# A change to a kernel

A Trainium2 kernel in raw Bass. Each change is traced through the code before it is run; then its result is given, and at the end why.

## The inputs

From the reference program:

~~~python
kernel_name = 'mk_gnn_ffn_d2_gnn_r16_6e0166'
~~~

The reference program's inputs, by name, type and shape:

~~~text
x: float32 [6250, 256]
src: int32 [100000]
dst: int32 [100000]
edge_attr_64: float32 [100000, 64]
edge_weight: float32 [100000]
L0_gnn_w_self: float32 [256, 256]
L0_gnn_w_neigh: float32 [256, 256]
L0_ffn_sW1: float32 [256, 256]
L0_ffn_sb1: float32 [256]
L0_ffn_sW2: float32 [256, 128]
L0_ffn_sb2: float32 [128]
L0_ffn_sW3: float32 [128, 256]
L0_ffn_sb3: float32 [256]
L0_ffn_eW1: float32 [4, 256, 128]
L0_ffn_eb1: float32 [4, 128]
L0_ffn_eW2: float32 [4, 128, 64]
L0_ffn_eb2: float32 [4, 64]
L0_ffn_eW3: float32 [4, 64, 256]
L0_ffn_eb3: float32 [4, 256]
L0_ffn_gW: float32 [256, 4]
L0_ffn_gb: float32 [4]
L1_gnn_u: float32 [64, 128]
L1_gnn_W1: float32 [448, 512]
L1_gnn_b1: float32 [512]
L1_gnn_W2: float32 [512, 256]
L1_gnn_b2: float32 [256]
L1_ffn_Wg: float32 [8, 256]
L1_ffn_bg: float32 [8]
L1_ffn_W1: float32 [8, 1024, 256]
L1_ffn_b1: float32 [8, 1024]
L1_ffn_W2: float32 [8, 256, 1024]
L1_ffn_b2: float32 [8, 256]
~~~

## The kernel

This version passes the check below. Parts that the changes do not touch are left out, as marked.

~~~python
import concourse.bass as bass
from concourse import mybir
from contextlib import ExitStack
P = 128
D = 256
N = 6250
NT = -(-N // P)
NP = NT * P
G = 7
NG = NT // G
E = 100000
RUN = 4
NC = -(-E // (P * RUN)) * RUN
EP = NC * P
PAD_KEY = NP
NB = NT + 1
RUNS = NC // RUN
SLOTS = 7
ITS = RUNS // SLOTS
assert ITS * SLOTS == RUNS
QC = 112
QJ = NC // QC
# ... lines 23 to 26 left out
assert QC * QJ == NC
# ... lines 28 to 30 left out
IJ = -(-NI4 // P)
AHEAD = 4
# ... lines 33 to 35 left out
assert NI4 % 8 == 0 and FIRST % 8 == 0
assert COUNT_ITS * SLOTS + 1 == NT + 1
assert COUNT_ITS * SLOTS + NT + 1 - SLOTS <= FIRST
assert RANKS * (NI4 - FIRST) // 8 >= NT + 1
EA = 64
ER = EA + 2
RING = 8
NX = 8
HX = 1024
NBLK = (2 * NP + NX * (P - 1)) // P
NBLK += NBLK % 2
SPARE = NBLK + 2 - 2 * NP // P
CAP = NP + P
ED = D + 1 + NX
assert NG % 2 == 1
LN_EPS = 1e-5
ROWS = 25
HALF_N = P * ROWS
f32 = mybir.dt.float32
i32 = mybir.dt.int32
bf16 = mybir.dt.bfloat16
ALU = mybir.AluOpType
ACT = mybir.ActivationFunctionType
AX = mybir.AxisListType
ds = bass.ds
class Chain:
    def __init__(self, engine, sem, base=0):
        self.engine, self.sem, self.base, self.n = engine, sem, base, 0
    def add(self, instruction):
        self.n += 1
        instruction.then_inc(self.sem, 1)
    def sync(self):
        self.engine.wait_ge(self.sem, self.base + self.n)
def wide(v, n):
    return v[:, :].unsqueeze(2).to_broadcast([P, G, n])
DENSE0_OWN = 59
XN_PARTS = (range(0, 4), range(4, G))
# ... lines 73 to 79 stand in the diff
        return (scope or ctx).enter_context(nc.sbuf_tensor(name, shape, dt))
    def sem(name):
        return ctx.enter_context(nc.semaphore(name))
    def dram(name, shape, dt=f32):
        return nc.dram_tensor(name, shape, dt, kind="Internal").ap()
    with ctx:
        xn_d = dram("xn_rows", [NP, D])
        edges_d = dram("sorted_edges", [EP, ER])
        item_d = dram("item_rows", [2, NI4 + P], i32)
        xd_d = dram("dispatched", [NX * CAP + SPARE * P, ED])
        hx_d = dram("hidden_parts", [NG * P, 4 * G * P])
        sum_d = dram("summed_rows", [NP + P, D])
        psum = ctx.enter_context(nc.psum_tensor("psum", [P, 8, 512], f32))
        ident = sb("ident", [P, P])
        iota_r = sb("iota_r", [P, P])
        upper = sb("upper", [P, P])
        ones = sb("ones", [P, P])
        xr = sb("xr", [P, NT, D])
        rstd = sb("rstd", [P, NT])
        nmr = sb("nmr", [P, NT])
        sd = sb("sd", [P, G])
        eps = sb("eps", [P, 1])
        early = ctx.enter_context(ExitStack())
        pos_i = sb("pos_i", [P, NC], i32, early)
        acc = sb("acc", [P, NB, D], f32, early)
        s_const = sem("constants")
        s_x = [sem(f"x_loaded{g}") for g in range(len(X_PARTS))]
        s_dst = sem("dst_loaded")
        s_src = sem("src_loaded")
        s_own = sem("vector_own")
        s_sgn = sem("source_counts")
        s_var = sem("variance_ready")
        s_sd = sem("deviation_ready")
        s_ln = sem("rstd_ready")
        s_xn = sem("xn_ready")
        s_xst = [sem(f"xn_stored{h}") for h in range(2)]
        s_cum = sem("counts_ready")
        s_off = sem("offsets_in_psum")
        s_cols = sem("source_rows_loaded")
        s_cols2 = sem("edge_rows_loaded")
        s_ef = sem("edge_rows_as_floats")
        s_et = sem("edge_rows_transposed")
        s_ec = sem("edge_columns_ready")
        s_tab = sem("tables_ready")
# ... lines 124 to 131 stand in the diff
            engine.sem_inc(s_turn, 1)
        def normalise(dve, own, x, g, ln, s_var, s_sd, s_rstd):
            nc.vector.memset(ln["nil"][:, 2:3], 0.0)
            for k in range(G):
                own.add(nc.vector.bn_stats(ln["stats"][:, k, :], x[:, ds(g * G + k, 1), :].squeeze(1)))
            own.sync()
            nc.vector.memset(ln["nil"][:, 0:1], 0.0)
            for k in range(G):
                own.add(nc.vector.bn_aggr(ln["mv"][:, k, :], ln["stats"][:, k, :]))
            own.sync()
            nc.vector.memset(ln["nil"][:, 1:2], 0.0).then_inc(s_var, 1)
            dve.wait_ge(s_sd, g + 1)
            own.add(nc.vector.reciprocal(ln["rstd"][:, :], ln["sd"][:, :]))
            own.sync()
            nc.vector.scalar_tensor_tensor(ln["nmr"][:, :], ln["mv"][:, :, 0], -1.0, ln["rstd"][:, :],
                                           ALU.mult, ALU.mult).then_inc(s_rstd, 1)
        def top_two(own, gt, g1, rev, n):
            for v, o, eq, sc, key, src in (("v1", "o1", "eq", "sc", "k1", "g"), ("v2", "o2", "eq2", "sc2", "k2", "g2")):
                if src == "g2":
                    own.add(nc.vector.scalar_tensor_tensor(gt["g2"][:, :, :], gt["o1"][:, :, :], -1e30, gt["g"][:, :, :], ALU.mult, ALU.add))
                    own.sync()
                own.add(nc.vector.tensor_reduce(g1[v][:, :], gt[src][:, :, :], AX.X, ALU.max))
                own.sync()
                own.add(nc.vector.tensor_tensor(gt[eq][:, :, :], gt[src][:, :, :], wide(g1[v], n), ALU.is_equal))
                own.sync()
                own.add(nc.vector.tensor_tensor(gt[sc][:, :, :], gt[eq][:, :, :], rev[:, 0:n].unsqueeze(1).to_broadcast([P, G, n]), ALU.mult))
                own.sync()
                own.add(nc.vector.tensor_reduce(g1[key][:, :], gt[sc][:, :, :], AX.X, ALU.max))
                own.sync()
                own.add(nc.vector.tensor_tensor(gt[o][:, :, :], gt[sc][:, :, :], wide(g1[key], n), ALU.is_equal))
                own.sync()
        def two_weights(own, g1):
            own.add(nc.vector.tensor_scalar(g1["t"][:, :], g1["x"][:, :], 1.0, None, ALU.add))
            own.sync()
# ... lines 166 to 169 left out
        with ExitStack() as ph:
            it_src = sb("it_src", [P, NC], i32, ph)
            dst_c = sb("dst_c", [P, NC], f32, ph)
            w_c = sb("w_c", [P, NC], f32, ph)
# ... lines 174 to 183 left out
            dst_i = sb("dst_i", [P, NC], i32, ph)
            src_i = sb("src_i", [P, NC], i32, ph)
            dst_f = sb("dst_f", [P, NC], f32, ph)
            src_f = sb("src_f", [P, NC], f32, ph)
            junk = sb("junk", [P, NC], f32, ph)
            junk2 = sb("junk2", [P, NC], f32, ph)
# ... lines 190 to 218 left out
            zero = sb("zero", [P, ED], f32, ph)
            kb = sb("kb", [P, NC], f32, ph)
            halves = [j[:, :].bitcast(bf16).rearrange("p (h c) -> p h c", h=2) for j in (junk, junk2)]
            mask, rank, pos = junk, dst_f, sb("pos", [P, NC], f32, ph)
# ... lines 223 to 231 left out
            with nc.Block() as block:
                @block.sync
                def _(sp):
# ... lines 235 to 242 left out
                    for g in range(NG):
                        for h, tiles in enumerate(XN_PARTS):
                            sp.wait_ge(s_xn, g * G + tiles[-1] + 1)
                            first = (g * G + tiles[0]) * P
                            sp.dma_start(xn_d[first:first + len(tiles) * P, :].rearrange("(t p) d -> p t d", p=P),
# ... lines 248 to 250 left out
                    with sp.Fori(0, ITS) as it:
                        for u in range(SLOTS):
                            done = sp.value_load(row_i[0:1, 3, ds(it * SLOTS + u, 1)], min_val=1, max_val=NI4 + RING)
                            sp.wait_ge(s_mm, done)
                            sp.sem_inc(s_free0, 1)
                    sp.wait_ge(s_row, 2)
                    sp.dma_start(item_d.unsqueeze(0), row4_i[:, :, :]).then_inc(s_rst, 16)
                    sp.wait_ge(s_rst, 16)
                @block.gpsimd
                def _(pool):
                    own = Chain(pool, s_const)
                    own.add(pool.memset(ident[:, :], 0.0))
                    own.add(pool.memset(ones[:, :], 1.0))
                    own.add(pool.iota(iota_i[:, :], pattern=[[1, P]], base=0, channel_multiplier=0))
                    own.add(pool.iota(thr_i[:, :], pattern=[[P, NB + 2]], base=0, channel_multiplier=0))
                    own.add(pool.memset(eps[:, :], LN_EPS))
                    own.add(pool.iota(item_i[:, :], pattern=[[P, IJ]], base=0, channel_multiplier=1))
                    own.add(pool.iota(zero[:, D:D + 1].bitcast(i32), pattern=[[0, 1]], base=NP, channel_multiplier=1))
                    own.add(pool.iota(bnum_i[:, :], pattern=[[1, RANKS * (NI4 - FIRST) // RING]], base=0, channel_multiplier=0))
                    own.sync()
                    own.add(pool.affine_select(out=ident[:, :], in_=ident[:, :], compare_op=ALU.not_equal,
                                               fill=1.0, base=0, pattern=[[-1, P]], channel_multiplier=1))
                    own.add(pool.affine_select(out=upper[:, :], in_=ones[:, :], compare_op=ALU.is_gt,
                                               fill=0.0, base=0, pattern=[[1, P]], channel_multiplier=-1))
                    own.add(pool.memset(acc[:, :, :], 0.0))
                    for h in range(2):
                        pool.wait_ge(s_xst[h], 16 * NG)
                    with pool.Fori(0, ITS) as it:
                        for u in range(SLOTS):
                            if u in (0, IDX_PARTS[1]):
                                pool.wait_ge(s_idx, it * 2 + (u > 0) + 1)
                                alone(pool)
                            pool.wait_ge(s_free0, it * SLOTS + u + 1)
                            alone(pool)
                            for c in range(u * RUN, (u + 1) * RUN):
                                pool.indirect_dma_start(
                                    out=rows[:, c, :], out_offset=None, in_=xn_d,
# ... lines 288 to 294 stand in the diff
                    act.dma_start(sum_d[NP:NP + P, :], zero[:, 0:D]).then_inc(s_xdz, 16)
                    def deviation(g):
                        act.wait_ge(s_var, g + 1)
                        nc.scalar.activation(sd[:, :], mv[:, :, 1], ACT.Sqrt, bias=eps[:, :]).then_inc(s_sd, 1)
                    def normalised(g):
                        act.wait_ge(s_ln, g + 1)
                        for h, tiles in enumerate(XN_PARTS):
                            if g > 0:
                                act.wait_ge(s_xst[h], 16 * g)
                            for k in tiles:
                                t = g * G + k
                                nc.scalar.activation(xn_st[:, k, :], xr[:, t, :], ACT.Identity,
                                                     bias=nmr[:, t:t + 1], scale=rstd[:, t:t + 1]).then_inc(s_xn, 1)
                    deviation(0)
                    for g in range(NG - 1):
                        deviation(g + 1)
                        normalised(g)
                    normalised(NG - 1)
                    act.wait_ge(s_ec, 2)
                    def indices(part, first):
                        c0, c1 = IDX_PARTS[part] * RUN, IDX_PARTS[part + 1] * RUN
                        nc.scalar.activation(idx[:, c0:c1], it_src[:, ds(first + c0, c1 - c0)], ACT.Copy).then_inc(s_idx, 1)
                    for part in range(2):
                        indices(part, 0)
                    act.wait_ge(s_sgn, 1)
                    for b in range(HALF_B, NB):
                        act.wait_ge(s_sgn, max(b - HALF_B, 1))
                        nc.scalar.activation(halves[1][:, b % 2, :], dst_f[:, :], ACT.Sign, scale=-1.0, bias=thr_h[:, b:b + 1],
                                             accum_out=cum[:, 0, b + 1:b + 2]).then_inc(s_sgn, 1)
                    def source_count(b):
                        act.wait_ge(s_cnt2, b + 1)
                        alone(act)
                        nc.scalar.activation(junk2[:, :], src_f[:, :], ACT.Sign, scale=-1.0, bias=thr_h[:, ds(b, 1)],
                                             accum_out=cum[:, 1, ds(b + 1, 1)]).then_inc(s_cnt2, 1)
                    act.wait_ge(s_sgn, NB - HALF_B + 1)
                    source_count(0)
                    act.wait_ge(s_ec, 6)
                    def weigh(it, u):
                        act.wait_ge(s_gat[u], it * (16 * RUN) + 16 * RUN)
                        alone(act)
                        for c in range(RUN):
                            row = rows[:, u * RUN + c, :]
                            last = nc.scalar.activation(row, row, ACT.Copy, scale=w_c[:, ds((it * SLOTS + u) * RUN + c, 1)])
                        last.then_inc(s_got, 1)
                    with act.Fori(0, COUNT_ITS) as it:
                        for u in range(SLOTS):
                            weigh(it, u)
                            if u + 1 in IDX_PARTS:
                                indices(IDX_PARTS.index(u + 1) - 1, (it + 1) * (SLOTS * RUN))
                            source_count(it * SLOTS + u + 1)
                    with act.Fori(COUNT_ITS, ITS - 1) as it:
                        for u in range(SLOTS):
                            weigh(it, u)
                            if u + 1 in IDX_PARTS:
                                indices(IDX_PARTS.index(u + 1) - 1, (it + 1) * (SLOTS * RUN))
                    for u in range(SLOTS):
                        weigh(ITS - 1, u)
                    act.wait_ge(s_xdz, 32)
                @block.vector
# ... lines 354 to 361 stand in the diff
                    own.add(nc.vector.tensor_copy(item_f[:, :], item_i[:, :]))
                    own.add(nc.vector.tensor_copy(bnum[:, :], bnum_i[:, :]))
                    own.add(nc.vector.memset(cum[:, :, 0:1], 0.0))
                    own.add(nc.vector.memset(base[:, :], 0.0))
                    own.add(nc.vector.memset(pos[:, :], 0.0))
                    own.add(nc.vector.memset(row_i[:, :, NI4:NI4 + AHEAD], 1))
                    own.add(nc.vector.memset(row4_i[:, :, NI4:NI4 + P], 0))
                    own.add(nc.vector.memset(tile_b0[:, NI4:NI4 + AHEAD], 0.0))
                    own.add(nc.vector.tensor_scalar(thr_h[:, :], thr_i[:, 1:NB + 1], -0.5, None, ALU.add))
                    dve.wait_ge(s_dst, 16)
                    own.add(nc.vector.tensor_copy(dst_f[:, :], dst_i[:, :]))
                    dve.wait_ge(s_cols, 16)
                    nc.vector.tensor_copy(raw_f[:, 0, :, :], raw_i[:, 0, :, :]).then_inc(s_ef, 1)
                    own.sync()
                    dve.sem_inc(s_sgn, 1)
                    def columns(n, to):
                        for h, (j0, j1) in enumerate(COL_PARTS):
                            dve.wait_ge(s_et, 2 * n + h + 1)
                            here = psum[:, 2 * n + h, 0:(j1 - j0) * QC]
                            if n == 0:
                                last = nc.vector.tensor_scalar(to[:, j0 * QC:j1 * QC], here, float(NP - 1), None, ALU.min)
                            else:
                                last = nc.vector.tensor_copy(to[:, j0 * QC:j1 * QC], here)
                            last.then_inc(s_ec, 1)
                    for g in range(NG):
                        for n, (g0, g1) in enumerate(X_PARTS):
                            if g == g0:
                                dve.wait_ge(s_x[n], 16)
                        own.sync()
                        for k in range(G):
                            own.add(nc.vector.bn_stats(stats[:, k, :], xr[:, g * G + k, :]))
                        own.sync()
                        for k in range(G):
                            own.add(nc.vector.bn_aggr(mv[:, k, :], stats[:, k, :]))
# ... lines 396 to 409 left out
                    for b in range(HALF_B):
                        if b >= 2:
                            dve.wait_ge(s_own, own.n - 1)
# ... lines 413 to 451 left out
                    own.add(nc.vector.tensor_scalar(upper_half, upper_half, float(NC), 0.5, ALU.add, ALU.mult))
# ... lines 453 to 485 left out
                    def table(row, at):
                        return nc.values_load_multi_w_load_instructions(
                            row_i[0:1, row, ds(at, AHEAD)], [mybir.EngineType.DVE], min_val=row, max_val=NB - 1 if row == 0 else RUNS,
                            skip_runtime_bounds_check_because="tiles and runs are clamped to the last")[1]
                    def onehots(i, u, run):
                        dve.wait_ge(s_mm, i + 1)
                        alone(dve)
# ... lines 493 to 495 left out
                    def products(first, half):
                        tiles = table(0, first + half * AHEAD)
                        runs = table(1, first + half * AHEAD + AHEAD)
                        for k in range(AHEAD):
                            u = half * AHEAD + k
                            onehots(first + u + AHEAD, (u + AHEAD) % RING, runs[k])
                            dve.wait_ge(s_mm, first + u + RING + 1)
                            dve.wait_ge(s_acc, first + u + RING)
# ... lines 504 to 508 left out
                    with dve.Fori(0, FIRST // RING) as it:
# ... lines 510 to 513 left out
                    own.add(nc.vector.tensor_scalar(cum[:, 1, 1:NB + 1], cum[:, 1, 1:NB + 1], float(NC), 0.5, ALU.add, ALU.mult))
# ... lines 515 to 531 left out
                    with dve.Fori(FIRST // RING, NI4 // RING) as it:
                        def ranks(r):
                            n = (it - FIRST // RING) * RANKS + r
                            dve.wait_ge(s_rank, n * 3 + 1)
                            alone(dve)
                            nc.vector.tensor_scalar(mask[:, :], kb[:, :], bnum[:, ds(n, 1)], None, ALU.is_equal).then_inc(s_rank, 1)
                            dve.wait_ge(s_rank, n * 3 + 2)
                            alone(dve)
# ... lines 540 to 542 left out
                            alone(dve)
# ... lines 544 to 550 left out
                    nc.vector.tensor_copy(pos_i[:, :], pos[:, :]).then_inc(s_rank, 1)
                @block.tensor
                def _(pe):
# ... lines 554 to 569 left out
                    def in_rows(bank, kinds):
                        for n, k in enumerate(kinds):
                            for j in range(IJ):
                                at = (n * IJ + j) * P
                                last = nc.tensor.matmul(psum[0:1, bank, at:at + P], tab[:, k, j:j + 1], ident[:, :], start=True, stop=True)
# ... lines 575 to 581 left out
                    def products(it):
                        for half in range(2):
                            at = it * RING + half * AHEAD
                            slots = nc.values_load_multi_w_load_instructions(
                                row_i[0:1, 2, ds(at, AHEAD)], [mybir.EngineType.PE], min_val=0, max_val=(SLOTS - 1) * RUN,
                                skip_runtime_bounds_check_because="a slot is a run's number modulo SLOTS")[1]
                            for k in range(AHEAD):
# ... lines 589 to 591 left out
                                run = pe.value_load(row_i[0:1, 1, ds(at + k, 1)], min_val=1, max_val=RUNS)
                                pe.wait_ge(s_got, run)
                                alone(pe)
# ... lines 595 to 598 left out
                    with pe.Fori(0, FIRST // RING) as it:
# ... lines 600 to 606 left out
                    with pe.Fori(FIRST // RING, NI4 // RING) as it:
# ... lines 608 to 617 left out
        with ExitStack() as ph3:
            stage = sb("stage", [P, 2, SC, ER], f32, ph3)
            sidx = sb("sidx", [P, 2, SC], i32, ph3)
            src3 = sb("src3", [P, NC], i32, ph3)
            w_self = sb("w_self", [P, 2, D], f32, ph3)
            w_neigh = sb("w_neigh", [P, 2, D], f32, ph3)
            w1 = sb("w1", [P, 2, 6, P], f32, ph3)
            b1 = sb("b1", [P, 6], f32, ph3)
            w2s = sb("w2s", [P, 2, P], f32, ph3)
            w2e = sb("w2e", [P, 4, P // 2], f32, ph3)
            b2 = sb("b2", [P, 3], f32, ph3)
            w3 = sb("w3", [P, 3, D], f32, ph3)
            b3 = sb("b3", [5, D], f32, ph3)
            gw = sb("gw", [P, 2, 4], f32, ph3)
            gb = sb("gb", [1, 4], f32, ph3)
            pair = sb("pair", [4, 2, P], f32, ph3)
            rev = sb("rev", [P, 8], f32, ph3)
            rev_i = sb("rev_i", [P, 8], i32, ph3)
            xs = sb("xs", [P, G, 2 * D], f32, ph3)
            tT = sb("tT", [P, 2, 4, P], f32, ph3)
            sq = sb("sq", [P, D], f32, ph3)
            ss = sb("ss", [P, G], f32, ph3)
            nrm = sb("nrm", [P, G], f32, ph3)
            rn = sb("rn", [P, G], f32, ph3)
            ln = {n: sb("ln_" + n, s, f32, ph3) for n, s in
                  (("stats", [P, G, 6]), ("mv", [P, G, 2]), ("sd", [P, G]), ("rstd", [P, G]), ("nmr", [P, G]), ("nil", [P, 4]))}
            yT = sb("yT", [P, 2, G * P], f32, ph3)
            h1 = sb("h1", [P, 6, G * P], f32, ph3)
            h2 = sb("h2", [P, 3, G * P], f32, ph3)
            gt = {n: sb("gt_" + n, [P, G, 4], f32, ph3) for n in ("l", "e", "g", "eq", "sc", "o1", "g2", "eq2", "sc2", "o2")}
            g1 = {n: sb("g1_" + n, [P, G], f32, ph3) for n in ("m", "s", "r", "v1", "k1", "v2", "k2", "d", "x", "t", "w1", "w2")}
            cf = sb("cf", [P, G, 5], f32, ph3)
            cfT = sb("cfT", [5, G * P], f32, ph3)
            gw1 = sb("gw1", [P, 2, 4, P], f32, ph3)
            s_w3 = sem("weights")
# ... lines 653 to 659 stand in the diff
            s_t1c = sem("l0_columns")
            s_gnn = sem("l0_gnn_products")
            s_ss = sem("l0_squares")
            s_nrm = sem("l0_norms")
            s_v3 = sem("l0_variance")
            s_sd3 = sem("l0_deviation")
            s_ln3 = sem("l0_rstd")
            s_y = sem("l0_ffn_rows")
            s_t2 = sem("l0_ffn_transposed")
            s_yT = sem("l0_ffn_columns")
            s_h1 = sem("l0_hidden1_products")
            s_h1c = sem("l0_hidden1")
            s_h2 = sem("l0_hidden2_products")
            s_h2c = sem("l0_hidden2")
            s_lg = sem("l0_logits")
            s_mx = sem("l0_shifted")
            s_ex = sem("l0_exponentials")
            s_df = sem("l0_gate_gap")
            s_ex2 = sem("l0_gate_ratio")
            s_cf = sem("l0_coefficients")
            s_cT = sem("l0_coefficients_transposed")
            s_cTc = sem("l0_coefficient_columns")
            s_gbr = sem("l0_gates_spread")
            s_h2g = sem("l0_hidden2_gated")
            s_y3 = sem("l0_ffn_products")
            s_x2 = sem("l0_rows_done")
            with nc.Block() as block:
                @block.sync
                def _(sp):
                    attr = a["attr"].rearrange("(p c) f -> p c f", p=P)
                    for h in range(2):
                        sp.dma_start(stage[:, h, :, :], attr[:, h * SC:(h + 1) * SC, :]).then_inc(s_att[h], 16)
                    sp.dma_start(src3[:, :], a["src"].rearrange("(p c) -> p c", p=P)).then_inc(s_src, 16)
                    for dst, src in (
                        (gw1[:, :, :, :], a["g_W1"][0:D, :].rearrange("(c p) (m n) -> p c m n", p=P, n=P)),
                        (w_self[:, :, :], a["w_self"].rearrange("(c p) n -> p c n", p=P)),
                        (w_neigh[:, :, :], a["w_neigh"].rearrange("(c p) n -> p c n", p=P)),
                        (w1[:, :, 0:2, :], a["sW1"].rearrange("(c p) (m n) -> p c m n", p=P, n=P)),
                        (w2s[:, :, :], a["sW2"].rearrange("(c p) n -> p c n", p=P)),
                        (w2e[:, :, :], a["eW2"].rearrange("e p n -> p e n")),
                        (w3[:, 0, :], a["sW3"]),
                        (w3[:, 1:3, :], a["eW3"].rearrange("(q e) k n -> (e k) q n", q=2)),
                        (b3[0:4, :], a["eb3"]),
                        (b3[4:5, :], a["sb3"].unsqueeze(0)),
                        (gw[:, :, :], a["gW"].rearrange("(c p) n -> p c n", p=P)),
                        (gb[:, :], a["gb"].unsqueeze(0)),
                        (b1[:, 0:2], a["sb1"].rearrange("(m p) -> p m", p=P)),
                        (b1[:, 2:6], a["eb1"].rearrange("e p -> p e")),
                        (b2[:, 0:1], a["sb2"].unsqueeze(1)),
                        (b2[:, 1:3], a["eb2"].rearrange("(q e) k -> (e k) q", q=2)),
                    ):
                        with nc.allow_non_contiguous_dma(reason="a few hundred biases"):
                            sp.dma_start(dst, src).then_inc(s_w3, 16)
                    for c in range(2):
# ... lines 714 to 720 stand in the diff
                    own = Chain(pool, s_c3)
                    own.add(pool.iota(rev_i[:, :], pattern=[[-1, 8]], base=8, channel_multiplier=0))
                    own.add(pool.memset(pair[:, :, :], 0.0))
                    own.add(pool.memset(cf[:, :, 4:5], 1.0))
                    own.sync()
                    for m in range(4):
                        own.add(pool.affine_select(out=pair[:, m // 2, m % 2 * (P // 2):(m % 2 + 1) * (P // 2)],
                                                   in_=pair[:, m // 2, m % 2 * (P // 2):(m % 2 + 1) * (P // 2)],
                                                   compare_op=ALU.not_equal, fill=1.0, base=-m,
# ... lines 730 to 750 stand in the diff
                    act.wait_ge(s_c3, 7)
                    act.sem_inc(s_t2, 1)
                    act.sem_inc(s_hx, 1)
                    act.sem_inc(s_ss, 1)
                    with act.Fori(0, NG) as g:
                        act.wait_ge(s_t2, g * G + 1)
                        alone(act)
                        for k in range(G):
                            t = g * G + k
                            nc.scalar.activation(xs[:, k, 0:D], xr[:, ds(t, 1), :].squeeze(1), ACT.Identity,
                                                 bias=nmr[:, ds(t, 1)], scale=rstd[:, ds(t, 1)])
                            nc.scalar.activation(xs[:, k, D:2 * D], acc[:, ds(t, 1), :].squeeze(1), ACT.Copy).then_inc(s_a, 1)
                        for k in range(G):
                            act.wait_ge(s_gnn, g * G + min(k | 1, G - 1) + 1)
                            act.wait_ge(s_ss, g * G + k + 1)
                            nc.scalar.activation(sq[:, :], psum[:, k // 2, k % 2 * D:(k % 2 + 1) * D], ACT.Square,
                                                 accum_out=ss[:, k:k + 1]).then_inc(s_ss, 1)
                        act.wait_ge(s_ss, g * G + G + 1)
                        nc.scalar.activation(nrm[:, :], ss[:, :], ACT.Sqrt).then_inc(s_nrm, 1)
                        act.wait_ge(s_v3, g + 1)
                        nc.scalar.activation(ln["sd"][:, :], ln["mv"][:, :, 1], ACT.Sqrt, bias=eps[:, :]).then_inc(s_sd3, 1)
                        act.wait_ge(s_ln3, g + 1)
                        alone(act)
                        for k in range(G):
                            nc.scalar.activation(xs[:, k, 0:D], xr[:, ds(g * G + k, 1), :].squeeze(1), ACT.Identity,
                                                 bias=ln["nmr"][:, k:k + 1], scale=ln["rstd"][:, k:k + 1]).then_inc(s_y, 1)
                        act.wait_ge(s_mx, g + 1)
                        nc.scalar.activation(gt["e"][:, :, :], gt["l"][:, :, :], ACT.Exp).then_inc(s_ex, 1)
                        act.wait_ge(s_hx, g * 16 + 1)
                        for n in range(12):
                            m, (c0, c1) = n // 2, HALVES[n % 2]
                            act.wait_ge(s_h1, g * 12 + n + 1)
                            nc.scalar.activation(h1[:, m, c0:c1], psum[:, 4 + n % 4, 0:c1 - c0], ACT.Relu,
                                                 bias=b1[:, m:m + 1]).then_inc(s_h1c, 1)
# ... lines 785 to 794 left out
                        alone(act)
# ... lines 796 to 806 left out
                def _(pe):
# ... lines 808 to 811 left out
                    with pe.Fori(0, NG) as g:
# ... lines 813 to 903 left out
                def _(dve):
                    dve.wait_ge(s_c3, 7)
                    nc.vector.tensor_copy(rev[:, :], rev_i[:, :]).then_inc(s_own3, 1)
                    with dve.Fori(0, NG) as g:
# ... lines 908 to 966 left out
                        assert own.n == DENSE0_OWN, own.n
# ... lines 968 to 981 left out
        with ExitStack() as ph4:
            aggT = sb("aggT", [EA + 1, NB, P], f32, ph4)
# ... lines 984 to 990 left out
            with ExitStack() as ph5:
# ... lines 992 to 996 left out
                with nc.Block() as block:
                    @block.sync
                    def _(sp):
# ... lines 1000 to 1002 left out
                        with sp.Fori(0, NI4 // STEP4) as it:
                            for half in range(2):
                                runs = nc.values_load_multi_w_load_instructions(
                                    items4[1:2, ds(it * STEP4 + half * RING, RING)], [mybir.EngineType.SP], min_val=0, max_val=NC // RUN - 1,
                                    skip_runtime_bounds_check_because="a run's number is clamped to the last")[1]
                                for k in range(RING):
                                    u = half * RING + k
                                    sp.wait_ge(s_prd, it * STEP4 + u + 1)
                                    sp.dma_start(rows4[:, u, :, :], edges_d[ds(runs[k] * (P * RUN), P * RUN), :].rearrange(
                                        "(p c) f -> p c f", c=RUN)).then_inc(s_row4[u], 16)
                        for u in range(HALF4):
                            sp.wait_ge(s_prd, NI4 + u + 1)
                            sp.dma_start(rows4[:, u, :, :], edges_d[EP - P * RUN:EP, :].rearrange("(p c) f -> p c f", c=RUN)).then_inc(s_row4[u], 16)
                    @block.tensor
                    def _(pe):
                        pe.sem_inc(s_prd, STEP4)
                        with pe.Fori(0, NI4 // STEP4) as it:
                            for u in range(STEP4):
                                pe.wait_ge(s_one, it * STEP4 + u + 1)
                                pe.wait_ge(s_add, it * STEP4 + u + 1)
                                for c in range(RUN):
                                    last = nc.tensor.matmul(psum[0:EA + 1, u % RING, 0:P], rows4[:, u, c, 0:EA + 1], hot4[:, u % RING, c, :],
# ... lines 1025 to 1027 left out
                        for b in range(NB):
                            last = nc.tensor.matmul(psum[:, 0, b:b + 1], aggT[EA:EA + 1, b, :], ones[EA:EA + 1, 0:1], start=True, stop=True)
                        last.then_inc(s_deg, 1)
                    @block.vector
                    def _(dve):
# ... lines 1033 to 1038 left out
                        def onehots(it, u):
                            dve.wait_ge(s_row4[u], it * 16 + 16)
                            dve.wait_ge(s_prd, STEP4 - RING + it * STEP4 + u + 1)
                            alone(dve)
                            nc.vector.scalar_tensor_tensor(
                                hot4[:, u % RING, :, :], iota_r[:, :].unsqueeze(1).to_broadcast([P, RUN, P]), tile_b[:, ds(it * STEP4 + u, 1)],
                                rows4[:, u, :, EA + 1:EA + 2].to_broadcast([P, RUN, P]), ALU.add, ALU.is_equal).then_inc(s_one, 1)
                        for u in range(HALF4):
                            onehots(0, u)
                        with dve.Fori(0, NI4 // STEP4) as it:
                            for quarter in range(4):
                                tiles = nc.values_load_multi_w_load_instructions(
                                    items4[0:1, ds(it * STEP4 + quarter * HALF4, HALF4)], [mybir.EngineType.DVE], min_val=0, max_val=NB - 1,
                                    skip_runtime_bounds_check_because="a tile's number is a count of at most NB - 1 buckets")[1]
                                for k in range(HALF4):
# ... lines 1054 to 1061 left out
                                    nc.vector.tensor_tensor(there, there, psum[0:EA + 1, u % RING, 0:P], ALU.add).then_inc(s_add, 1)
# ... lines 1063 to 1066 left out
            with ExitStack() as ph6:
                gw1e = sb("gw1e", [EA, 4, P], f32, ph6)
# ... lines 1069 to 1078 left out
                xs6 = sb("xs6", [P, 2, G, ED], f32, ph6)
# ... lines 1080 to 1112 left out
                with nc.Block() as block:
                    @block.sync
                    def _(sp):
                        with nc.allow_non_contiguous_dma(reason="a few hundred biases"):
                            for dst, src in (
                                (gw1e[:, :, :], a["g_W1"][D:D + EA, :].rearrange("p (m n) -> p m n", n=P)),
                                (gw1u, a["g_W1"][D + EA:D + EA + P, :].rearrange("p (m n) -> p m n", n=P)),
# ... lines 1120 to 1143 left out
                    def _(pool):
# ... lines 1145 to 1153 left out
                        def dispatch(g):
                            pool.wait_ge(s_pl7, g + 1)
                            for k in range(G):
                                for n in range(2):
                                    pool.indirect_dma_start(
                                        out=xd_d, out_offset=bass.IndirectOffsetOnAxis(ap=id6[:, g % 2, n, k:k + 1], axis=0),
                                        in_=xs6[:, g % 2, k, :], in_offset=None).then_inc(s_dp[k], 16)
# ... lines 1161 to 1212 left out
                    def _(pe):
# ... lines 1214 to 1217 left out
                        def hidden(g):
                            for n, (c0, c1) in enumerate(HALVES):
                                pe.wait_ge(s_a5, NG * G + g * G + c1 // P)
                                nc.tensor.matmul(psum[0:EA, n, 0:c1 - c0], ones[:, 0:EA], spread[:, c0 // P:c1 // P, :].rearrange("p k n -> p (k n)"),
                                                 start=True, stop=True).then_inc(s_t5, 1)
                            pe.wait_ge(s_tc5, NG * G + g * 2 + 2)
                            for n in range(8):
# ... lines 1225 to 1227 left out
                                mean = aggT[0:EA, ds(g * G + c0 // P, (c1 - c0) // P), :].rearrange("p k n -> p (k n)")
# ... lines 1229 to 1269 left out
                    def _(dve):
# ... lines 1271 to 1277 left out
                        def node_columns(g):
                            for n, (c0, c1) in enumerate(HALVES):
                                dve.wait_ge(s_t5, NG * G + g * 2 + n + 1)
                                mean = aggT[0:EA, ds(g * G + c0 // P, (c1 - c0) // P), :]
                                nc.vector.tensor_tensor(mean, mean, psum[0:EA, n, 0:c1 - c0].rearrange("p (k n) -> p k n", n=P), ALU.mult).then_inc(s_tc5, 1)
# ... lines 1283 to 1299 left out
                        def gates(own, g):
# ... lines 1301 to 1314 left out
                            own.add(nc.vector.tensor_tensor(xs6[:, g % 2, :, D + 1:ED], gt5["sc"][:, :, :], gt5["sc2"][:, :, :], ALU.add))
# ... lines 1316 to 1352 left out
        with ExitStack() as ph7:
# ... lines 1354 to 1357 left out
            with ExitStack() as ph8:
                zero8 = sb("zero8", [P, ED], f32, ph8)
# ... lines 1360 to 1372 left out
                with nc.Block() as block:
# ... lines 1374 to 1379 left out
                    def _(dve):
                        own = Chain(dve, s_own4, 4)
                        nc.vector.memset(zero8[:, 0:D], 0.0).then_inc(s_n7, 1)
                        nc.vector.memset(zero8[:, D + 1:ED], 0.0).then_inc(s_n7, 1)
# ... lines 1384 to 1416 left out
                    def _(pool):
# ... lines 1418 to 1423 left out
                        for e in range(NX):
                            pool.indirect_dma_start(out=xd_d, out_offset=bass.IndirectOffsetOnAxis(ap=pad_i[:, e:e + 1], axis=0),
                                                    in_=zero8[:, :], in_offset=None).then_inc(s_pad, 16)
                        pool.wait_ge(s_pad, 16 * NX)
            with ExitStack() as ph9:
                xb = sb("xb", [P, 2, ED], f32, ph9)
# ... lines 1430 to 1451 left out
                with nc.Block() as block:
                    @block.sync
                    def _(sp):
                        for u in range(2):
                            first = sp.value_load(rtab[0:1, u:u + 1], min_val=0, max_val=NX * CAP + (SPARE - 1) * P)
                            sp.dma_start(xb[:, u, :], xd_d[ds(first, P), :]).then_inc(s_in[u], 16)
                        with sp.Fori(0, NBLK // 2) as it:
                            for u in range(2):
                                first = sp.value_load(rtab[0:1, ds(it * 2 + u + 2, 1)], min_val=0, max_val=NX * CAP + (SPARE - 1) * P)
                                sp.wait_ge(s_xc, it * 2 + u + 1)
                                sp.dma_start(xb[:, u, :], xd_d[ds(first, P), :]).then_inc(s_in[u], 16)
# ... lines 1463 to 1466 left out
                    def _(pool):
                        def tokens(j, u):
                            pool.wait_ge(s_xc, j + 1)
                            alone(pool)
# ... lines 1471 to 1473 left out
                        with pool.Fori(0, NBLK // 2) as it:
                            for u in range(2):
                                j = it * 2 + u
                                pool.wait_ge(s_yw, j + 1)
                                alone(pool)
                                pool.indirect_dma_start(
                                    out=sum_d, out_offset=bass.IndirectOffsetOnAxis(ap=meta[:, u, 0:1].bitcast(i32), axis=0),
                                    in_=yb[:, u, :], in_offset=None, compute_op=ALU.add).then_inc(s_yo, 16)
# ... lines 1482 to 1484 left out
                    def _(pe):
# ... lines 1486 to 1507 left out
                        with pe.Fori(0, NBLK // 2) as it:
# ... lines 1509 to 1527 left out
                    def _(act):
# ... lines 1529 to 1533 left out
                        with act.Fori(0, NBLK // 2) as it:
                            for u in range(2):
# ... lines 1536 to 1539 left out
                                alone(act)
# ... lines 1541 to 1547 left out
                                alone(act)
# ... lines 1549 to 1553 left out
                    def _(dve):
                        def columns(j, u):
                            dve.wait_ge(s_xt, j + 1)
                            if not isinstance(j, int):
                                dve.wait_ge(s_meta, j - 1)
                                alone(dve)
                            nc.vector.tensor_copy(early[:, u, :], xb[:, u, D:ED])
# ... lines 1561 to 1567 left out
                        with dve.Fori(0, NBLK // 2) as it:
                            for u in range(2):
# ... lines 1570 to 1573 left out
                                alone(dve)
# ... lines 1575 to 1582 left out
def kernel(**inputs):
# ... lines 1584 to 1588 left out
    arrays = {
# ... lines 1590 to 1593 left out
        "attr": _np.pad(_np.pad(given["edge_attr_64"], ((0, EP - E), (0, 0))), ((0, 0), (0, ER - EA)), constant_values=1.0),
# ... lines 1595 to 1616 left out
~~~

## The check

Each version is built for the chip and then run in the instruction-level simulator with its race detector on. The run must end, and the outputs must be finite and agree with the reference within bounds. A version can fail by a data race, a semaphore race, a deadlock, NaN or inf, wrong values, a read of memory that it has not written, or a refusal by the build. The simulator fills memory that was never written with NaN and refuses most reads of bytes that still belong to an earlier tile.

## Change 1, to the kernel above

~~~diff
--- before.py
+++ after.py
@@ -73,7 +73,9 @@
 assert NB % 5 == 0
 HALVES = ((0, 4 * P), (4 * P, G * P))
 SC = 28
-assert NC % (2 * SC) == 0
+FLIGHT = 4
+PER_SLOT = SC // FLIGHT
+assert NC % (2 * SC) == 0 and SC % FLIGHT == 0
 def build(nc, a, out):
     ctx = ExitStack()
     def sb(name, shape, dt=f32, scope=None):
@@ -124,8 +126,6 @@
         s_tabT = sem("tables_in_rows")
         s_row = sem("rows_ready")
         s_rst = sem("item_tables_moved")
-        s_sum2 = sem("counts_summed_up")
-        s_z = sem("zero_ready")
         s_xdz = sem("dispatch_zeroed")
         s_turn = sem("turns")
         def alone(engine):
@@ -288,7 +288,7 @@
                                     in_offset=bass.IndirectOffsetOnAxis(ap=idx[:, c:c + 1], axis=0)).then_inc(s_gat[u], 16)
                 @block.scalar
                 def _(act):
-                    act.wait_ge(s_z, 2)
+                    act.wait_ge(s_own, 2)
                     act.wait_ge(s_const, 7)
                     act.dma_start(xd_d[NX * CAP:NX * CAP + SPARE * P, :].rearrange("(r p) d -> p r d", p=P),
                                   zero[:, :].unsqueeze(1).to_broadcast([P, SPARE, ED])).then_inc(s_xdz, 16)
@@ -354,8 +354,8 @@
                 def _(dve):
                     own = Chain(dve, s_own)
                     dve.sem_inc(s_acc, RING)
-                    nc.vector.memset(zero[:, 0:D], 0.0).then_inc(s_z, 1)
-                    nc.vector.memset(zero[:, D + 1:ED], 0.0).then_inc(s_z, 1)
+                    own.add(nc.vector.memset(zero[:, 0:D], 0.0))
+                    own.add(nc.vector.memset(zero[:, D + 1:ED], 0.0))
                     dve.wait_ge(s_const, 11)
                     own.add(nc.vector.tensor_copy(iota_r[:, :], iota_i[:, :]))
                     own.add(nc.vector.tensor_copy(thr[:, :], thr_i[:, 1:NB + 1]))
@@ -653,7 +653,7 @@
             s_att = [sem(f"attributes_loaded{h}") for h in range(2)]
             s_side = sem("scatter_sides_ready")
             s_own3 = sem("l0_vector_own")
-            s_sca = [sem(f"scattered{h}") for h in range(2)]
+            s_sca = [sem(f"scattered{j}") for j in range(FLIGHT)]
             s_c3 = sem("l0_constants")
             s_a = sem("l0_normalised")
             s_t1 = sem("l0_transposed")
@@ -714,7 +714,8 @@
                         sp.dma_start(w1[:, c, 2:6, :], a["eW1"][:, c * P:(c + 1) * P, :].rearrange("e p n -> p e n")).then_inc(s_w3, 16)
                     with sp.Fori(0, NC // SC // 2 - 1) as it:
                         for h in range(2):
-                            sp.wait_ge(s_sca[h], (it + 1) * (16 * SC))
+                            for j in range(FLIGHT):
+                                sp.wait_ge(s_sca[j], (it * 2 + h + 1) * (16 * PER_SLOT))
                             sp.dma_start(stage[:, h, :, :], attr[:, ds((it + 1) * (2 * SC) + h * SC, SC), :]).then_inc(s_att[h], 16)
                 @block.gpsimd
                 def _(pool):
@@ -730,21 +731,29 @@
                                                    pattern=[[0, P // 2]], channel_multiplier=1))
                     own.sync()
                     pool.wait_ge(s_src, 32)
-                    with pool.Fori(0, NC // SC // 2) as it:
+                    def scatter(it, h, first):
+                        pool.wait_ge(s_att[h], it * 16 + 16)
+                        alone(pool)
+                        at = ds(it * (2 * SC) + h * SC, SC)
+                        pool.tensor_copy(sidx[:, h, :], pos_i[:, at]).then_inc(s_side, 1)
+                        pool.tensor_copy(stage[:, h, :, EA + 1], src3[:, at]).then_inc(s_side, 1)
+                        pool.wait_ge(s_side, it * 4 + 2 * h + 2)
+                        alone(pool)
+                        for c in range(SC):
+                            if not first or c >= FLIGHT:
+                                landed = it * (2 * PER_SLOT) + h * PER_SLOT + c // FLIGHT
+                                pool.wait_ge(s_sca[c % FLIGHT], landed * 16)
+                                alone(pool)
+                            pool.indirect_dma_start(
+                                out=edges_d, out_offset=bass.IndirectOffsetOnAxis(ap=sidx[:, h, c:c + 1], axis=0),
+                                in_=stage[:, h, c, :], in_offset=None).then_inc(s_sca[c % FLIGHT], 16)
+                    scatter(0, 0, True)
+                    scatter(0, 1, False)
+                    with pool.Fori(1, NC // SC // 2) as it:
                         for h in range(2):
-                            pool.wait_ge(s_att[h], it * 16 + 16)
-                            alone(pool)
-                            at = ds(it * (2 * SC) + h * SC, SC)
-                            pool.tensor_copy(sidx[:, h, :], pos_i[:, at]).then_inc(s_side, 1)
-                            pool.tensor_copy(stage[:, h, :, EA + 1], src3[:, at]).then_inc(s_side, 1)
-                            pool.wait_ge(s_side, it * 4 + 2 * h + 2)
-                            alone(pool)
-                            for c in range(SC):
-                                pool.indirect_dma_start(
-                                    out=edges_d, out_offset=bass.IndirectOffsetOnAxis(ap=sidx[:, h, c:c + 1], axis=0),
-                                    in_=stage[:, h, c, :], in_offset=None).then_inc(s_sca[h], 16)
-                    for h in range(2):
-                        pool.wait_ge(s_sca[h], 16 * SC * (NC // SC // 2))
+                            scatter(it, h, False)
+                    for j in range(FLIGHT):
+                        pool.wait_ge(s_sca[j], 16 * PER_SLOT * (NC // SC))
                 @block.scalar
                 def _(act):
                     act.wait_ge(s_w3, 16 * 18)
~~~

### Trace

1. The hunks, in the diff's order.
 - Constants: `FLIGHT = 4`, `PER_SLOT = SC // FLIGHT`, and a wider assert.
 - Semaphores `s_sum2` and `s_z` are removed.
 - ScalarE, first block: `act.wait_ge(s_z, 2)` becomes `act.wait_ge(s_own, 2)`, ahead of two DMAs out of `zero`.
 - VectorE, first block: the two memsets of `zero` now go through `own.add`, so they increment `s_own`.
 - `s_sca` grows from 2 to 4 semaphores, one per flight slot instead of one per half.
 - Sync engine: four waits before each refill of `stage[:, h]`.
 - GpSimd: the loop body becomes `scatter(it, h, first)`. Trip 0 is peeled, the loop runs from 1, each scatter but the first four waits on its slot, and the final waits cover four slots.

2. Constants. `E = 100000` and `P * RUN = 512` give 196 runs, so `NC = 784`. `SC = 28`, so `PER_SLOT = 7` and `NC // SC = 28` halves, which is 14 trips of two. 784 % 56 = 0 and 28 % 4 = 0, so the assert holds.

3. Semaphore budget. Two names go and `s_sca` gains two, so the count in scope during the dense block is unchanged. The Trainium skill gives 256 per NeuronCore, and the total is not raised. No printed line uses `s_sum2`. The only printed users of `s_z` are the three lines the diff rewrites. A use inside the left-out lines cannot be seen and is not assumed.

4. Does `act.wait_ge(s_own, 2)` mean that both memsets of `zero` are done? `own = Chain(dve, s_own)` starts at base 0. Before the memsets VectorE runs only `dve.sem_inc(s_acc, RING)`, which is another semaphore. Increments 1 and 2 of `s_own` are therefore the memsets of `zero[:, 0:D]` and `zero[:, D + 1:ED]`. The third comes from the copy to `iota_r`, later on the same engine. The Trainium skill's PSUM page calls the VectorE queue strict FIFO, and a PSUM-side rule there says that engine-attached increments fire on completion. So the value 2 stands for these two instructions, and later increments only raise it.
 Column `D` is written by the GpSimd iota. It is the seventh `own.add` on `s_const`, and the unchanged `act.wait_ge(s_const, 7)` guards it. All 265 columns thus have a writer ahead of the DMA.

5. Can that wait hang, or does the shift of two break the VectorE chain? The memsets come before `dve.wait_ge(s_const, 11)` and wait on nothing, so ScalarE is released. `own.sync()` waits for `base + n`, and `dve.wait_ge(s_own, own.n - 1)` is also relative, so both shift with the count. `DENSE0_OWN` is asserted on the chain of the later dense block, whose semaphore is `s_own3`, and does not see the shift. No printed wait holds an absolute value of `s_own` except the new one.

6. GpSimd, trip 0, half 0: `scatter(0, 0, True)`. The wait on `s_att[0]` is for 16, met by the first load. The two copies raise `s_side` to 2, and the wait is `0 + 0 + 2 = 2`. For `c = 0..3` there is no slot wait, and each scatter goes to a fresh semaphore. At `c = 4`, `landed = 1`, so the wait is `s_sca[0] >= 16`. At `c = 27`, `landed = 6`, slot 3, and the wait is 96. Exactly six scatters on slot 3 came before it. Each slot ends this half with 7 scatters, that is 112.

7. Half 1 of trip 0: `scatter(0, 1, False)`. The wait on `s_side` is 4, after four copies. At `c = 0`, `landed = 7`, so the wait is 112, which the seven of half 0 deliver. The last is `c = 27`: `landed = 7 + 6 = 13`, a wait for 208, with 13 earlier on slot 3. A plain `0` for `it` keeps `ds(28, 28)` and the wait values as integers. The kernel already calls `source_count(0)` with `ds(b, 1)` in the same way.

8. A middle trip, `it = 6`, half 1. `s_att[1] >= 112` means seven loads: the first plus refills from Sync trips 0 to 5. `s_side` must reach `24 + 2 + 2 = 28`; six full trips gave 24 and this trip four. The slot wait at `c = 0` is `landed = 84 + 7 = 91`, and 13 earlier halves times 7 is 91. Last trip, `it = 13`, half 1, `c = 27`: `landed = 182 + 7 + 6 = 195`, the 196th scatter on its slot. The final wait is `16 * 7 * 28 = 3136 = 16 * 196`. Every target is reached.

9. Can increments of two transfers mix on one slot? The DMA page warns that two DMAs in flight on one semaphore can fill each other's count, and asks for one semaphore per slot in flight. Here the next scatter on slot `j` is issued only after `pool.wait_ge(s_sca[c % FLIGHT], landed * 16)` has seen every earlier one on that slot. At most one transfer per slot is open, so each multiple of 16 belongs to one known transfer. The suspicion of a semaphore race closes on that line.

10. Does the Sync refill overwrite `stage[:, h]` under a scatter? At trip `it`, half `h`, it waits for `(it * 2 + h + 1) * 112` on all four slots. For `it = 0, h = 0` that is 112 each, all 28 scatters of half 0. For `it = 0, h = 1` it is 224, through half 1. For `it = 12, h = 1` it is `26 * 112`, after 26 halves. GpSimd may already be issuing the next half from the other buffer, but by step 9 a slot cannot pass the target without the required transfers having landed. The refill is ordered after its readers.

11. `sidx[:, h]` and the column `stage[:, h, :, EA + 1]` are rewritten by GpSimd in trip `it`. The wait `s_att[h] >= it * 16 + 16` needs the refill, and the refill needed all scatters of that half in trip `it - 1`. For `it = 0` there is no earlier reader. The scatter reads come after the wait on `s_side`, so both copies have completed. No GpSimd core reads stale bytes.

12. Is there a cycle? Sync waits only on slot counts from halves GpSimd has already been able to issue, since the first two loads precede the loop. GpSimd waits on slots that its own earlier scatters raise, and on refills that depend on earlier halves. Sync runs 13 trips and GpSimd 14, so loads per half are 1 + 13 = 14. No circle.

13. Scatters into `edges_d` write with up to 4 in flight, where before as many as 28 of a half could overlap. Any conflict between rows would only become rarer. The last four waits hold the block's end for all 784 scatters before `edges_d` is read. Operands and shapes of the scatter are unchanged, and no SBUF was added. `alone(pool)` only adds to `s_turn`, on which no printed line waits.

14. Weighing. No fault was met. The riskiest new access is the refill of `stage[:, h]` beside scatters, closed by the four waits `(it * 2 + h + 1) * (16 * PER_SLOT)` together with the per-slot wait before each scatter but the first four. What remains is a possible use of `s_sum2`, or an absolute count of `s_own`, in left-out lines. The forecast is that the version passes.

Verdict before the run: it passes the check (chance of passing: 90 in 100).

### Result

The version passed the check. It also gave the right result on a Trainium2 chip.

## Why change 1 passed

A near version failed with a semaphore race:

~~~text
SemaphoreRace: Pool (I-3338) waits for semaphore $158 scattered0 >= 16, which can be met by Pool (I-3326) (incremented it to 16) and also by Pool (I-3332) (incremented it to 48): on hardware the wait may pass after either.
~~~

From that version to this one (the hunks that bear on the fault; 3 others are left out):

~~~diff
--- before.py
+++ after.py
@@ -74,6 +74,7 @@
 HALVES = ((0, 4 * P), (4 * P, G * P))
 SC = 28
-FLIGHT = 3
-assert NC % (2 * SC) == 0
+FLIGHT = 4
+PER_SLOT = SC // FLIGHT
+assert NC % (2 * SC) == 0 and SC % FLIGHT == 0
 def build(nc, a, out):
     ctx = ExitStack()
@@ -655,5 +654,5 @@
             s_side = sem("scatter_sides_ready")
             s_own3 = sem("l0_vector_own")
-            s_sca = [sem(f"scattered{h}") for h in range(2)]
+            s_sca = [sem(f"scattered{j}") for j in range(FLIGHT)]
             s_c3 = sem("l0_constants")
             s_a = sem("l0_normalised")
@@ -716,5 +715,6 @@
                     with sp.Fori(0, NC // SC // 2 - 1) as it:
                         for h in range(2):
-                            sp.wait_ge(s_sca[h], (it + 1) * (16 * SC))
+                            for j in range(FLIGHT):
+                                sp.wait_ge(s_sca[j], (it * 2 + h + 1) * (16 * PER_SLOT))
                             sp.dma_start(stage[:, h, :, :], attr[:, ds((it + 1) * (2 * SC) + h * SC, SC), :]).then_inc(s_att[h], 16)
                 @block.gpsimd
@@ -732,22 +732,27 @@
                     own.sync()
                     pool.wait_ge(s_src, 32)
-                    with pool.Fori(0, NC // SC // 2) as it:
+                    def scatter(it, h, first):
+                        pool.wait_ge(s_att[h], it * 16 + 16)
+                        alone(pool)
+                        at = ds(it * (2 * SC) + h * SC, SC)
+                        pool.tensor_copy(sidx[:, h, :], pos_i[:, at]).then_inc(s_side, 1)
+                        pool.tensor_copy(stage[:, h, :, EA + 1], src3[:, at]).then_inc(s_side, 1)
+                        pool.wait_ge(s_side, it * 4 + 2 * h + 2)
+                        alone(pool)
+                        for c in range(SC):
+                            if not first or c >= FLIGHT:
+                                landed = it * (2 * PER_SLOT) + h * PER_SLOT + c // FLIGHT
+                                pool.wait_ge(s_sca[c % FLIGHT], landed * 16)
+                                alone(pool)
+                            pool.indirect_dma_start(
+                                out=edges_d, out_offset=bass.IndirectOffsetOnAxis(ap=sidx[:, h, c:c + 1], axis=0),
+                                in_=stage[:, h, c, :], in_offset=None).then_inc(s_sca[c % FLIGHT], 16)
+                    scatter(0, 0, True)
+                    scatter(0, 1, False)
+                    with pool.Fori(1, NC // SC // 2) as it:
                         for h in range(2):
-                            pool.wait_ge(s_att[h], it * 16 + 16)
-                            alone(pool)
-                            at = ds(it * (2 * SC) + h * SC, SC)
-                            pool.tensor_copy(sidx[:, h, :], pos_i[:, at]).then_inc(s_side, 1)
-                            pool.tensor_copy(stage[:, h, :, EA + 1], src3[:, at]).then_inc(s_side, 1)
-                            pool.wait_ge(s_side, it * 4 + 2 * h + 2)
-                            alone(pool)
-                            for c in range(SC):
-                                if c >= FLIGHT:
-                                    pool.wait_ge(s_sca[h], it * (16 * SC) + 16 * (c - FLIGHT + 1))
-                                    alone(pool)
-                                pool.indirect_dma_start(
-                                    out=edges_d, out_offset=bass.IndirectOffsetOnAxis(ap=sidx[:, h, c:c + 1], axis=0),
-                                    in_=stage[:, h, c, :], in_offset=None).then_inc(s_sca[h], 16)
-                    for h in range(2):
-                        pool.wait_ge(s_sca[h], 16 * SC * (NC // SC // 2))
+                            scatter(it, h, False)
+                    for j in range(FLIGHT):
+                        pool.wait_ge(s_sca[j], 16 * PER_SLOT * (NC // SC))
                 @block.scalar
                 def _(act):
~~~

The place that could most easily have broken is throttling scatters with a semaphore shared by several open transfers. The near version did that: `pool.wait_ge(s_sca[h], it * (16 * SC) + 16 * (c - FLIGHT + 1))` with `FLIGHT = 3`. At `c = 3` in the first half it waits for 16 while three scatters on `s_sca[0]` may be open. The message names `scattered0 >= 16`, met by I-3326 (to 16) or I-3332 (to 48); these are likely the scatters for `c = 0` and `c = 2`.

The passing version gives each flight slot its own semaphore, `s_sca[c % FLIGHT]`, and waits for `landed * 16` before reusing it. Only one transfer per slot is open, so each target has one possible last incrementer. The message names the ambiguous wait, and the Trainium skill's DMA page gives the rule: one semaphore per in-flight slot.

The Sync and final waits count 7 per slot per half, and 16 * 7 * 28 = 3136 matches 196 scatters per slot. The original kernel also shared `s_sca[h]`, but waited only for the whole half, 28 scatters, so no partial count was read. In the near version the refill still waited for the whole half; whether its early throttle would corrupt data on a chip is not run.

The trace in hindsight. The forecast was right. Step 9 decided it: the wait `pool.wait_ge(s_sca[c % FLIGHT], landed * 16)` leaves one open transfer per slot. The recounted targets agree: 96 and 112 in the first half, 208 at the end of the second, `landed` of 91 in the middle trip, 195 at the last, then 3136. Step 5 put the `DENSE0_OWN` chain on `s_own3`, though the line that builds that chain is left out. Steps 3 and 14 left open other uses of `s_z`, `s_sum2` or an absolute count of `s_own` in unseen lines; the pass settles that none breaks the build or the run.

To carry over. When a change limits how many DMAs are in flight by waiting on partial counts, check that every increment such a wait does not count is ordered after the wait or after the increments it counts; one open transfer per semaphore gives this, and on a shared semaphore so does a wait that counts every transfer not ordered after it.
